# A change to a kernel

A Trainium2 kernel in raw Bass. Each change is traced through the code before it is run; then its result is given, and at the end why.

## The inputs

From the reference program:

~~~python
kernel_name = 'mk_adj_ffn_d1_adj_r2_c6b4ce'
_drawn_inputs = setup_inputs
def setup_inputs(seed: int=0):
    np.random.seed(seed)
    _w = jnp.asarray
    def _rec_inputs():
        import jax
        import jax.numpy as jnp
        _gk = jax.random.key(seed)
        x = -0.0002928 + 1 * jax.random.normal(jax.random.fold_in(_gk, 1), (32, 256, 128), jnp.float32)
        _a = jax.random.bernoulli(jax.random.fold_in(_gk, 2), 0.03125, (32, 256, 256))
        _a = jnp.logical_or(_a, jnp.swapaxes(_a, -1, -2))
        _a = jnp.logical_or(_a, jnp.eye(256, dtype=bool))
        _af = _a.astype(jnp.float32)
        adj = _af
        return (x, adj)
    x, adj = _rec_inputs()
    def _L0_gnn_setup():
        import jax, jax.numpy as jnp
        import numpy as np
        B, N, D_IN, D_OUT = (16, 512, 128, 128)
        NEG_INF = -9000000000000000.0
        LRELU_SLOPE = 0.2
        key = jax.random.key(seed)
        k1, k2, k3, k4 = jax.random.split(key, 4)
        x = jax.random.normal(k1, (B, N, D_IN), dtype=jnp.float32)
        adj_matrix = jax.random.randint(k2, (B, N, N), 0, 2).astype(jnp.float32)
        w_lim = float(np.sqrt(6.0 / (D_IN + D_OUT)))
        a_lim = float(np.sqrt(6.0 / (2 * D_OUT + 1)))
        W = jax.random.uniform(k3, (D_IN, D_OUT), minval=-w_lim, maxval=w_lim, dtype=jnp.float32)
        a = jax.random.uniform(k4, (2 * D_OUT, 1), minval=-a_lim, maxval=a_lim, dtype=jnp.float32)
        return {'x': x, 'adj_matrix': adj_matrix, 'W': W, 'a': a}
    _L0_gnn_all = _L0_gnn_setup()
    _L0_gnn_in = {k: v for k, v in _L0_gnn_all.items() if k in ('W', 'a')}
    del _L0_gnn_all
    def _L0_ffn_setup():
        import jax, jax.numpy as jnp
        import numpy as np
        TOP_K = 2
        key = jax.random.key(seed)
        ks = jax.random.split(key, 4)
        B, L, D, H, E = (8, 2048, 128, 512, 8)
        s = 0.02
        return {'x': jax.random.normal(ks[0], (B, L, D), jnp.float32), 'Wg': jax.random.normal(ks[1], (D, E), jnp.float32) * s, 'bg': jnp.zeros((E,), jnp.float32), 'W1': jax.random.normal(ks[2], (E, D, H), jnp.float32) * s, 'b1': jnp.zeros((E, H), jnp.float32), 'W2': jax.random.normal(ks[3], (E, H, D), jnp.float32) * s, 'b2': jnp.zeros((E, D), jnp.float32)}
    _L0_ffn_all = _L0_ffn_setup()
    _L0_ffn_in = {k: v for k, v in _L0_ffn_all.items() if k in ('Wg', 'bg', 'W1', 'b1', 'W2', 'b2')}
    del _L0_ffn_all
    return {'x': x, 'adj': adj, 'L0_gnn_W': _L0_gnn_in['W'], 'L0_gnn_a': _L0_gnn_in['a'], 'L0_ffn_Wg': _L0_ffn_in['Wg'], 'L0_ffn_bg': _L0_ffn_in['bg'], 'L0_ffn_W1': _L0_ffn_in['W1'], 'L0_ffn_b1': _L0_ffn_in['b1'], 'L0_ffn_W2': _L0_ffn_in['W2'], 'L0_ffn_b2': _L0_ffn_in['b2']}
def setup_inputs(seed=0):
    import zlib
    import numpy as np
    out = dict(_drawn_inputs(seed))
    spreads = {'L0_ffn_bg': (0.0, 0.1), 'L0_ffn_b1': (0.0, 0.494), 'L0_ffn_b2': (0.0, 0.1)}
    factors = {}
    for name, (base, spread) in spreads.items():
        noise = np.random.default_rng([zlib.crc32(name.encode()), seed]).standard_normal(out[name].shape)
        drawn = base * np.exp(spread * noise) if base else spread * noise
        out[name] = jnp.asarray(drawn.astype(out[name].dtype))
    for name, factor in factors.items():
        out[name] = (out[name] * factor).astype(out[name].dtype)
    return out
~~~

## The kernel

This version passes the check below. Parts that the changes do not touch are left out, as marked.

~~~python
from contextlib import ExitStack
import concourse.bass as bass
from concourse import mybir
F32 = mybir.dt.float32
F32R = mybir.dt.float32r
BF16 = mybir.dt.bfloat16
I32 = mybir.dt.int32
U32 = mybir.dt.uint32
ALU = mybir.AluOpType
ACT = mybir.ActivationFunctionType
AX = mybir.AxisListType
P = 128
G, N, D = 32, 256, 128
T = N // P
E, H, K = 8, 512, 2
C = H // P
TOK = G * N
TILES = TOK // P
ROW = D + 2
STRIDE = TOK + P
SLOTS = TOK * K // P + E
PAD_ROWS = (E) * P
XS_ROWS = E * STRIDE + PAD_ROWS
SKIP = TOK * K
NEG = -9000000000000000.0
SLOPE = 0.2
EPS = 1e-5
RB = 4
RING = 8
CH = 8
NCH = TILES // CH
SEMAPHORES = """
    consts_made ident_zero weights_in ffn_weights_in wt_ps wt_sb wa_ps wa_sb wrep_ready
    ln1_stats ln2_stats moments_ready log_ready root_ready newton1 newton2 rstd_ready
    shift_ready xhat_ready xhat_t_ps xhat_t_sb h_ps dst_ps h_sb dst_sb relu_sb
    mask_ready e_max negmax_ready p_ready rinv_ready p_t_ps p_t_sb attn_ps
    x1_ready rows_ready
    xn_t_ps xn_t_sb logits_ps logits_sb top_ready index_ready picks_ready gap_ready gap_exp
    gate_den gate_first gates_ready onehot_ready sel_ready count_ps pos_ready posmask_ready
    slots_ready base_ready dest_ready dest_moved base_init dest_init
    w1_hi w2_hi w1_lo w2_lo
    cnt_ready over_ready ntile_ready ntri_ready cumend_ready comp_ready eid_ready span_ready
    spanmul_ready rowsum_ready tab_f tab_ready pads_done dummy_done
    xt_ps xt_hi xt_lo up_ps biased gelu_done gt_ps gt_hi gt_lo down_ps y_half y_full y_scaled
    first_add second_add stored passed_pool passed_dve
""".split()
def build(nc, x, adj, W, a, Wg, bg, W1, b1, W2, b2, out):
    xs = nc.dram_tensor("routed_rows", (XS_ROWS, ROW), F32, kind="Internal").ap()
    ytok = nc.dram_tensor("expert_out", (K * TOK, D), F32, kind="Internal").ap()
    x_tiles = x.rearrange("g (t p) d -> p (g t) d", p=P)
    out_tiles = out.rearrange("g (t p) d -> p (g t) d", p=P)
    adj_tiles = adj.rearrange("g (t p) j -> g p t j", p=P)
    y_tiles = ytok.rearrange("(k n p) d -> k p n d", k=K, p=P)
    with ExitStack() as ctx:
        def sb(name, shape, dt=F32):
            return ctx.enter_context(nc.sbuf_tensor(name, shape, dt))
        s = {n: ctx.enter_context(nc.semaphore(n)) for n in SEMAPHORES}
        x_in = [ctx.enter_context(nc.semaphore(f"x_in{i}")) for i in range(2)]
        adj_in = [ctx.enter_context(nc.semaphore(f"adj_in{i}")) for i in range(2)]
        rows_sent = [ctx.enter_context(nc.semaphore(f"rows_sent{i}")) for i in range(RB)]
        tile_in = [ctx.enter_context(nc.semaphore(f"tile_in{i}")) for i in range(RING)]
        tile_out = [ctx.enter_context(nc.semaphore(f"tile_out{i}")) for i in range(RING)]
        y_in = [ctx.enter_context(nc.semaphore(f"y_in{i}")) for i in range(4)]
        bank = [ctx.enter_context(nc.psum_tensor(f"bank{i}", [P, 512], F32)) for i in range(8)]
        X = sb("X", [P, TILES, D])
        ident = sb("ident", [P, P])
        ident16 = sb("ident16", [P, P], BF16)
        tri = sb("tri", [P, P], BF16)
        ones = sb("ones", [P, P], BF16)
        iota_e = sb("iota_e", [P, E])
        Waug = sb("Waug", [P, D + 2])
        Wsb = sb("Wsb", [P, D])
        WT = sb("WT", [P, P])
        a_sb = sb("a_sb", [P, 2])
        wa2 = sb("wa2", [P, P])
        Wg_sb = sb("Wg_sb", [P, E])
        bg_rep = sb("bg_rep", [P, E])
        b1_rep = sb("b1_rep", [P, E, H])
        b2_rep = sb("b2_rep", [P, E, D])
# ... lines 80 to 82 left out
        W2hl = sb("W2hl", [P, E * C, 2, D], F32R)
        W1s = Wstage[:, 0, :]
        W2s = Wstage[:, 1, :].rearrange("p (b d) -> p b d", d=D)
        adj_sb = sb("adj_sb", [P, 2, T, N])
        stat = sb("stat", [P, 2, 2, T, 6])
# ... lines 88 to 135 left out
        def part(*shape):
            n = 1
            for d in shape:
                n *= d
            taken[0] += n
            names = "abc"[:len(shape)]
            return spare[:, taken[0] - n:taken[0]].rearrange(
                f"p ({' '.join(names)}) -> p {' '.join(names)}", **dict(zip(names, shape)))
# ... lines 144 to 156 left out
        def ready(eng, name, g):
            eng.wait_ge(s[name], g + 1)
        def freed(eng, name, g, depth=2):
            if not isinstance(g, int) or g >= depth:
                eng.wait_ge(s[name], g + 1 - depth)
        def alone(eng):
            eng.sem_inc(s["passed_pool" if eng is nc.gpsimd else "passed_dve"], 1)
        def steps_of(eng, start, count, unroll, lag, step, before=None):
            before = before or (lambda i: None)
            for i in range(start):
                if i % unroll == 0:
                    before(i)
                step(i, i % unroll)
            with eng.Fori(start, count - unroll + 1, unroll) as i0:
                before(i0)
                for j in range(unroll):
                    step(i0 + j, j)
            for i in range(count, count + lag):
                if i % unroll == 0:
                    before(i)
                step(i, i % unroll)
        def read_experts(eng, experts, first):
            def read(i):
                lo, hi = first, RING - 1
                if isinstance(i, int):
                    lo, hi = max(lo, -i), min(hi, SLOTS - i)
                _, values = nc.values_load_multi_w_load_instructions(
                    eid_i[0:1, bass.ds(i + lo, hi - lo)], engines=[eng.engine], min_val=0, max_val=E - 1,
                    skip_runtime_bounds_check_because="the table is made as a minimum with E - 1")
                for q in range(lo, hi):
                    experts[q] = values[q - lo]
            return read
        def on(i, lag, count):
            return not isinstance(i, int) or 0 <= i - lag < count
        def norms(u):
            if not isinstance(u, int):
                return slice(0, 2)
            return slice(0 if u < G else 1, 2 if u >= 4 else 1)
        LAST = 8
        AHEAD = 1
        FIRST = 12
        block = ctx.enter_context(nc.Block())
        @block.sync
        def _(sp):
            def load_x(g, b):
                freed(sp, "ln1_stats", g)
                sp.dma_start(X[:, bass.ds(g * T, T), :], x_tiles[:, bass.ds(g * T, T), :]).then_inc(x_in[b], 16)
            def load_adj(g, b):
                freed(sp, "mask_ready", g)
                sp.dma_start(adj_sb[:, b, :, :], adj_tiles[bass.ds(g, 1)].rearrange("o p t j -> (o p) t j")
                             ).then_inc(adj_in[b], 16)
            load_x(0, 0)
            sp.dma_start(Wsb[:], W).then_inc(s["weights_in"], 16)
            sp.dma_start(a_sb[:], a.rearrange("(k o) x -> o (k x)", k=2), allow_slow_non_contiguous=True).then_inc(s["weights_in"], 16)
            load_x(1, 1)
            sp.dma_start(Wg_sb[:], Wg).then_inc(s["weights_in"], 16)
            sp.dma_start(bg_rep[:], bg.rearrange("(o e) -> o e", o=1).to_broadcast([P, E])).then_inc(s["weights_in"], 16)
            load_adj(0, 0)
            load_adj(1, 1)
            for g in range(2, AHEAD + 2):
                load_x(g, g % 2)
            sp.dma_start(W1s.rearrange("p (e h) -> p e h", e=E), W1.rearrange("e d h -> d e h")).then_inc(s["ffn_weights_in"], 16)
            sp.dma_start(W2s, W2.rearrange("e (c p) d -> p (e c) d", p=P)).then_inc(s["ffn_weights_in"], 16)
            sp.dma_start(b1_rep[:].rearrange("p e h -> p (e h)"),
                         b1.rearrange("(o e) h -> o (e h)", o=1).to_broadcast([P, E * H])).then_inc(s["ffn_weights_in"], 16)
            sp.dma_start(b2_rep[:].rearrange("p e h -> p (e h)"),
                         b2.rearrange("(o e) h -> o (e h)", o=1).to_broadcast([P, E * D])).then_inc(s["ffn_weights_in"], 16)
            whole = (G - AHEAD) // 2 * 2
            with sp.Fori(2, whole - 1, 2) as g0:
                for b in range(2):
                    load_adj(g0 + b, b)
                    load_x(g0 + b + AHEAD, (b + AHEAD) % 2)
            for g in range(whole, G):
                load_adj(g, g % 2)
                if g + AHEAD < G:
                    load_x(g + AHEAD, (g + AHEAD) % 2)
            sp.wait_ge(s["consts_made"], 1)
            for t in range(E):
                sp.dma_start(xs[E * STRIDE + t * P:E * STRIDE + (t + 1) * P, :], pad_rows[:]).then_inc(s["pads_done"], 16)
            sp.wait_ge(s["tab_ready"], 1)
            for e in range(E):
                r = sp.value_load(base_i[0:1, e:e + 1], min_val=0, max_val=E * STRIDE - P)
                sp.dma_start(xs[bass.ds(r, P), :], pad_rows[:]).then_inc(s["pads_done"], 16)
            sp.wait_ge(s["pads_done"], 16 * 2 * E)
            for b in range(RB):
                sp.wait_ge(rows_sent[b], 16 * T * K * G // RB)
            def load_tile(i, b):
                r = sp.value_load(row_i[0:1, bass.ds(i, 1)], min_val=0, max_val=XS_ROWS - P)
                if not isinstance(i, int) or i >= RING:
                    sp.wait_ge(tile_out[b], (i - b) * 2)
                sp.dma_start(xt[:, b, :], xs[bass.ds(r, P), :]).then_inc(tile_in[b], 16)
            steps_of(sp, RING, SLOTS, RING, 0, load_tile)
            for b in range(RING):
                sp.wait_ge(tile_out[b], 16 * SLOTS // RING)
# ... lines 251 to 267 left out
        def _(pool):
# ... lines 269 to 274 left out
            pool.memset(low8[:], 0.0)
            pool.memset(rows[:], 0.0).then_inc(s["ident_zero"], 1)
            pool.wait_ge(s["ident_zero"], 1)
            pool.affine_select(out=ident[:], in_=ident[:], compare_op=ALU.not_equal, fill=1.0, base=0,
                               pattern=[[-1, P]], channel_multiplier=1)
# ... lines 280 to 293 left out
            pool.iota(dest[:], pattern=[[P, T], [TOK, K]], base=0, channel_multiplier=1,
                      allow_small_or_imprecise_dtypes=True).then_inc(s["consts_made"], 1)
            def send_rows(g, b):
                if not isinstance(g, int) or g >= RB:
# ... lines 298 to 304 left out
                pool.tensor_tensor(W1lo[:, bass.ds(g * P, P)], W1s[:, bass.ds(g * P, P)],
                                   W1hi[:, bass.ds(g * P, P)].bitcast(F32), ALU.subtract).then_inc(s["w1_lo"], 1)
                ready(pool, "w2_hi", g)
                alone(pool)
                pool.tensor_tensor(W2hl[:, bass.ds(g, 1), 1, :].rearrange("p o d -> p (o d)"),
                                   W2s[:, bass.ds(g, 1), :].rearrange("p o d -> p (o d)"),
                                   W2hl[:, bass.ds(g, 1), 0, :].rearrange("p o d -> p (o d)").bitcast(F32),
                                   ALU.subtract).then_inc(s["w2_lo"], 1)
                ready(pool, "dest_ready", g)
                alone(pool)
                pool.tensor_scalar(dest[:], dest[:], float(N), None, ALU.add).then_inc(s["dest_moved"], 1)
                ready(pool, "slots_ready", g)
                alone(pool)
                for t in range(T):
                    for k in range(K):
                        pool.indirect_dma_start(xs, bass.IndirectOffsetOnAxis(ap=slot[:, b, t, k:k + 1], axis=0),
                                                rows[:, b, t, k, :], None).then_inc(rows_sent[b], 16)
            pool.wait_ge(s["consts_made"], 1)
            steps_of(pool, RB, G, RB, 0, send_rows)
            def send_tile(i, b):
                ready(pool, "y_scaled", i)
                alone(pool)
                pool.indirect_dma_start(ytok, bass.IndirectOffsetOnAxis(ap=xt[:, b, D + 1:D + 2].bitcast(I32), axis=0),
                                        ys[:, b, :], None, bounds_check=SKIP - 1, oob_is_err=False
                                        ).then_inc(tile_out[b], 16)
            steps_of(pool, RING, SLOTS, RING, 0, send_tile)
        @block.tensor
        def _(pe):
            pe.wait_ge(s["consts_made"], 1)
            pe.wait_ge(s["weights_in"], 64)
            nc.tensor.transpose(bank[0][:, 0:P], Wsb[:], ident[:]).then_inc(s["wt_ps"], 1)
            pe.wait_ge(s["wt_sb"], 1)
            nc.tensor.matmul(bank[1][:, 0:2], WT[:], a_sb[:], start=True, stop=True).then_inc(s["wa_ps"], 1)
            pe.wait_ge(s["wrep_ready"], 3)
            def transpose_xhat(g, b):
                ready(pe, "xhat_ready", g)
                freed(pe, "xhat_t_sb", g, 1)
                for t in range(T):
                    m = nc.tensor.transpose(bank[0][:, t * P:(t + 1) * P], xhat[:, b, t, :], ident[:])
                m.then_inc(s["xhat_t_ps"], 1)
            def project(g, b):
                ready(pe, "xhat_t_sb", g)
                freed(pe, "h_sb", g, 1)
                for t in range(T):
                    m = nc.tensor.matmul(bank[1][:, t * (D + 2):(t + 1) * (D + 2)], xhatT[:, b, t * P:(t + 1) * P],
                                         Waug[:], start=True, stop=True)
                m.then_inc(s["h_ps"], 1)
                ready(pe, "mask_ready", g)
                freed(pe, "relu_sb", g, 1)
                for t in range(T):
                    nc.tensor.matmul(bank[2][:, t * N:(t + 1) * N], wa2[:], xhatT[:, b, :], start=True, stop=False)
                    m = nc.tensor.matmul(bank[2][:, t * N:(t + 1) * N], ident16[:], mask[:, b, t, :],
                                         start=False, stop=True)
                m.then_inc(s["dst_ps"], 1)
            def transpose_p(g, b):
                ready(pe, "p_ready", g)
                freed(pe, "p_t_sb", g, 1)
                for j in range(T):
                    for t in range(T):
                        m = nc.tensor.transpose(bank[3][:, j * N + t * P:j * N + (t + 1) * P],
                                                p_sb[:, b, t, j * P:(j + 1) * P], ident[:])
                m.then_inc(s["p_t_ps"], 1)
            def attend(g, b):
                ready(pe, "p_t_sb", g)
                freed(pe, "x1_ready", g, 1)
                for t in range(T):
                    for j in range(T):
                        m = nc.tensor.matmul(bank[4][:, t * D:(t + 1) * D], pT[:, b, j, t * P:(t + 1) * P],
                                             h_sb[:, b, j, 0:D], start=(j == 0), stop=(j == T - 1))
                m.then_inc(s["attn_ps"], 1)
            def transpose_xn(g, b, rb):
                ready(pe, "rows_ready", g)
                freed(pe, "xn_t_sb", g, 1)
                for t in range(T):
                    m = nc.tensor.transpose(bank[5][:, t * P:(t + 1) * P], rows[:, rb, t, 0, 0:D], ident[:])
                m.then_inc(s["xn_t_ps"], 1)
            def gate(g, b):
                ready(pe, "xn_t_sb", g)
                freed(pe, "logits_sb", g, 1)
                for t in range(T):
                    m = nc.tensor.matmul(bank[6][:, t * E:(t + 1) * E], xnT[:, b, t * P:(t + 1) * P], Wg_sb[:],
                                         start=True, stop=True)
                m.then_inc(s["logits_ps"], 1)
            def count(g, b):
                ready(pe, "sel_ready", g)
                freed(pe, "base_ready", g, 1)
                c = bank[7]
                nc.tensor.matmul(c[:, 0:E], tri[:], sel[:, b, 0, :], start=True, stop=True)
                nc.tensor.matmul(c[:, E:2 * E], tri[:], sel[:, b, 1, :], start=True, stop=False)
                nc.tensor.matmul(c[:, E:2 * E], ones[:], sel[:, b, 0, :], start=False, stop=True)
                nc.tensor.matmul(c[:, 2 * E:3 * E], ones[:], sel[:, b, 0, :], start=True, stop=False)
                nc.tensor.matmul(c[:, 2 * E:3 * E], ones[:], sel[:, b, 1, :], start=False, stop=True
                                 ).then_inc(s["count_ps"], 1)
            def first_layer(i, j):
                b = j % 2
                if on(i, 2, G):
                    transpose_xhat(i - 2, b)
                if on(i, 4, G):
                    transpose_p(i - 4, b)
                if on(i, 6, G):
                    transpose_xn(i - 6, b, (j - 6) % RB)
                if on(i, 4, G):
                    attend(i - 4, b)
                if on(i, 7, G):
                    count(i - 7, 1 - b)
                if on(i, 6, G):
                    gate(i - 6, b)
                if on(i, 2, G):
                    project(i - 2, b)
            steps_of(pe, FIRST, G, RB, LAST, first_layer)
            pe.wait_ge(s["tab_ready"], 1)
            pe.wait_ge(s["base_ready"], G)
            pe.wait_ge(s["w1_lo"], G)
            pe.wait_ge(s["w2_lo"], G)
            def turn_x(i, b, r):
                pe.wait_ge(tile_in[r], (i - r) * 2 + 16)
                freed(pe, "xt_lo", i)
                nc.tensor.transpose(bank[b][:, 0:P], xt[:, r, 0:D], ident[:]).then_inc(s["xt_ps"], 1)
            def up(i, b, e):
                ready(pe, "xt_lo", i)
                freed(pe, "biased", i)
                hi, lo = W1hi[:, bass.ds(e * H, H)], W1lo[:, bass.ds(e * H, H)]
                o = bank[2 + b]
                nc.tensor.matmul(o[:], xTh[:, b, :], hi, start=True, stop=False)
                nc.tensor.matmul(o[:], xTh[:, b, :], lo, start=False, stop=False)
                nc.tensor.matmul(o[:], xTl[:, b, :], hi, start=False, stop=True).then_inc(s["up_ps"], 1)
            def turn_g(i, b):
                ready(pe, "gelu_done", i)
                freed(pe, "gt_lo", i)
                for c in range(C):
                    m = nc.tensor.transpose(bank[4 + b][:, c * P:(c + 1) * P], g_sb[:, b, c * P:(c + 1) * P], ident[:])
                m.then_inc(s["gt_ps"], 1)
# ... lines 437 to 449 left out
            def expert_step(i, j):
                b = j % 2
                if on(i, 0, SLOTS):
                    turn_x(i, b, j)
                if on(i, 1, SLOTS):
                    up(i - 1, 1 - b, experts[j - 1])
                if on(i, 2, SLOTS):
                    turn_g(i - 2, b)
                if on(i, 3, SLOTS):
                    down(i - 3, 1 - b, experts[j - 3])
# ... lines 460 to 462 left out
        def _(act):
            nc.scalar.preload_act_table_set("natural_log_exp_and_others")
            act.wait_ge(s["wt_ps"], 1)
            nc.scalar.activation(WT[:], bank[0][:, 0:P], ACT.Copy).then_inc(s["wt_sb"], 1)
            def roots(u, b, step):
                n = norms(u)
                if step == 0:
                    ready(act, "moments_ready", u)
                    nc.scalar.activation(root[:, b, 0, n, :], mean_var[:, b, n, :, 1], ACT.Ln, bias=eps_t[:, 0:1]
                                         ).then_inc(s["log_ready"], 1)
                else:
                    ready(act, "log_ready", u)
                    nc.scalar.activation(root[:, b, 1, n, :], root[:, b, 0, n, :], ACT.Exp, scale=-0.5
                                         ).then_inc(s["root_ready"], 1)
            def norm1(g, b):
                ready(act, "shift_ready", g)
                freed(act, "xhat_t_ps", g)
                for t in range(T):
                    m = nc.scalar.activation(xhat[:, b, t, :], X[:, bass.ds(g * T + t, 1), :].rearrange("p o d -> p (o d)"),
                                             ACT.Identity, bias=shift[:, b, t:t + 1], scale=root[:, b, 2, 0, t:t + 1])
                m.then_inc(s["xhat_ready"], 1)
            def take_scores(g, b, step):
                if step == 1:
                    ready(act, "h_sb", g)
                    freed(act, "p_ready", g)
                    for t in range(T):
                        m = nc.scalar.activation(relu_sb[:, b, t, :], bank[2][:, t * N:(t + 1) * N], ACT.Relu,
                                                 bias=h_sb[:, b, t, D:D + 1], scale=1.0 - SLOPE)
                    m.then_inc(s["relu_sb"], 1)
                    return
                ready(act, "h_ps", g)
                freed(act, "attn_ps", g)
                nc.scalar.activation(h_sb[:, b, :, :].rearrange("p t d -> p (t d)"), bank[1][:, 0:T * (D + 2)],
                                     ACT.Copy).then_inc(s["h_sb"], 1)
                ready(act, "dst_ps", g)
                freed(act, "e_max", g)
                nc.scalar.activation(dst_sb[:, b, :, :].rearrange("p t n -> p (t n)"), bank[2][:], ACT.Copy, scale=SLOPE).then_inc(s["dst_sb"], 1)
            def exps(g, b, t):
                if t == 0:
                    ready(act, "negmax_ready", g)
                    freed(act, "p_t_ps", g)
                    freed(act, "rinv_ready", g)
                m = nc.scalar.activation(p_sb[:, b, t, :], relu_sb[:, b, t, :], ACT.Exp, bias=nmax[:, b, t:t + 1],
                                         accum_out=psums[:, b, t:t + 1])
                if t == T - 1:
                    m.then_inc(s["p_ready"], 1)
            def copy_out(g, b, ps, dst, src, done, user):
                ready(act, ps, g)
                freed(act, user, g)
                nc.scalar.activation(dst, src, ACT.Copy).then_inc(s[done], 1)
            def gate_exp(g, b):
                ready(act, "gap_ready", g)
                nc.scalar.activation(gap[:, b, 1, :], gap[:, b, 0, :], ACT.Exp).then_inc(s["gap_exp"], 1)
            def split_weights(g):
                if isinstance(g, int) and g == 0:
                    act.wait_ge(s["ffn_weights_in"], 64)
                nc.scalar.activation(W1hi[:, bass.ds(g * P, P)], W1s[:, bass.ds(g * P, P)], ACT.Copy
                                     ).then_inc(s["w1_hi"], 1)
                nc.scalar.activation(W2hl[:, bass.ds(g, 1), 0, :].rearrange("p o d -> p (o d)"),
                                     W2s[:, bass.ds(g, 1), :].rearrange("p o d -> p (o d)"), ACT.Copy
                                     ).then_inc(s["w2_hi"], 1)
            def first_layer(i, j):
                b = j % 2
                c = 1 - b
                if on(i, 3, G):
                    take_scores(i - 3, c, 0)
                if on(i, 1, G + 4):
                    roots(i - 1, c, 0)
                if on(i, 3, G):
                    take_scores(i - 3, c, 1)
                if on(i, 1, G + 4):
                    roots(i - 1, c, 1)
                if on(i, 2, G):
                    copy_out(i - 2, b, "xhat_t_ps", xhatT[:, b, :], bank[0][:, 0:N], "xhat_t_sb", "dst_ps")
                if on(i, 4, G):
                    copy_out(i - 4, b, "p_t_ps", pT[:, b, :, :].rearrange("p j n -> p (j n)"), bank[3][:],
                             "p_t_sb", "attn_ps")
                if on(i, 6, G):
                    copy_out(i - 6, b, "xn_t_ps", xnT[:, b, :], bank[5][:, 0:N], "xn_t_sb", "logits_ps")
                if on(i, 7, G):
                    gate_exp(i - 7, c)
                if on(i, 5, G):
                    split_weights(i - 5)
                if on(i, 1, G):
                    norm1(i - 1, c)
                if on(i, 3, G):
                    exps(i - 3, c, 0)
                    exps(i - 3, c, 1)
            steps_of(act, FIRST, G, 2, LAST, first_layer)
            def expert_step(i, j):
                b = j % 2
                if on(i, 0, SLOTS):
                    ready(act, "xt_ps", i)
                    freed(act, "up_ps", i)
                    nc.scalar.activation(xTh[:, b, :], bank[b][:, 0:P], ACT.Copy).then_inc(s["xt_hi"], 1)
                if on(i, 5, SLOTS):
                    n, r = i - 5, (j - 5) % RING
                    ready(act, "y_full", n)
                    if isinstance(i, int):
                        if n >= RING:
                            act.wait_ge(tile_out[r], n // RING * 16)
                    else:
                        act.wait_ge(tile_out[r], (i - j) * 2 - (0 if j >= 5 else 16))
                    nc.scalar.activation(ys[:, r, :], yb[:, 1 - b, :], ACT.Copy, scale=xt[:, r, D:D + 1]
                                         ).then_inc(s["y_scaled"], 1)
                if on(i, 2, SLOTS):
                    ready(act, "gt_ps", i - 2)
                    freed(act, "down_ps", i - 2)
                    nc.scalar.activation(gTh[:, b, :], bank[4 + b][:], ACT.Copy).then_inc(s["gt_hi"], 1)
                if on(i, 1, SLOTS):
                    ready(act, "biased", i - 1)
                    freed(act, "gt_ps", i - 1)
                    nc.scalar.activation(g_sb[:, 1 - b, :], hb[:, 1 - b, :], ACT.Gelu).then_inc(s["gelu_done"], 1)
            steps_of(act, 2 * RING, SLOTS, RING, 5, expert_step)
        @block.vector
        def _(dve):
            dve.wait_ge(s["consts_made"], 1)
            dve.tensor_copy(ident16[:], ident[:]).then_inc(s["wrep_ready"], 1)
            dve.tensor_copy(base[:], base0[:]).then_inc(s["base_init"], 1)
            dve.wait_ge(s["wa_ps"], 1)
            dve.tensor_scalar(Waug[:, D:D + 2], bank[1][:, 0:2], 1.0 - SLOPE, None, ALU.mult).then_inc(s["wrep_ready"], 1)
            dve.tensor_copy(Waug[:, 0:D], Wsb[:]).then_inc(s["wa_sb"], 1)
            dve.tensor_copy(wa2[:], bank[1][:, 1:2].to_broadcast([P, P])).then_inc(s["wrep_ready"], 1)
            dve.wait_ge(s["wa_sb"], 1)
            dve.wait_ge(s["base_init"], 1)
            def xg(g, t):
                return X[:, bass.ds(g * T + t, 1), :].rearrange("p o d -> p (o d)")
            def stats(g, b, norm, done, t):
                m = dve.bn_stats(stat[:, b, norm, t, :], xg(g, t))
                if t == T - 1:
                    m.then_inc(s[done], 1)
            def moments(i, b):
                n = norms(i)
                if n.start == 0:
                    ready(dve, "ln1_stats", i)
                if n.stop == 2:
                    ready(dve, "ln2_stats", i - 4)
                alone(dve)
                for q in range(n.start, n.stop):
                    for t in range(T):
                        m = dve.bn_aggr(mean_var[:, b, q, t, :], stat[:, b, q, t, :])
                m.then_inc(s["moments_ready"], 1)
            def newton(u, b, step):
                n = norms(u)
                src, dst, num, op, done, wait = [
                    (mean_var[:, b, n, :, 1], 2, EPS, ALU.add, "newton1", "root_ready"),
                    (root[:, b, 2, n, :], 3, -0.5, ALU.mult, "newton2", "newton1"),
                    (root[:, b, 3, n, :], 2, 1.5, ALU.add, "rstd_ready", "newton2")][step]
                ready(dve, wait, u)
                dve.scalar_tensor_tensor(out=root[:, b, dst, n, :], in0=src, scalar=num, in1=root[:, b, 1, n, :],
                                         op0=op, op1=ALU.mult).then_inc(s[done], 1)
            def make_shift(g, b):
                ready(dve, "rstd_ready", g)
                dve.scalar_tensor_tensor(out=shift[:, b, :], in0=mean_var[:, b, 0, :, 0], scalar=-1.0,
                                         in1=root[:, b, 2, 0, :], op0=ALU.mult, op1=ALU.mult
                                         ).then_inc(s["shift_ready"], 1)
            def norm2(g, rb, t, u):
# ... lines 620 to 625 left out
                if t == T - 1:
                    m.then_inc(s["rows_ready"], 1)
            def make_mask(g, b):
                dve.wait_ge(adj_in[b], (g - b) * 8 + 16)
                freed(dve, "dst_ps", g)
                dve.tensor_scalar(mask[:, b, :, :], adj_sb[:, b, :, :], 0.0, NEG / SLOPE, ALU.is_le, ALU.mult
                                  ).then_inc(s["mask_ready"], 1)
            def row_maxima(g, b):
                ready(dve, "relu_sb", g)
                ready(dve, "dst_sb", g)
                alone(dve)
                for t in range(T):
                    m = dve.tensor_tensor_reduce(relu_sb[:, b, t, :], relu_sb[:, b, t, :], dst_sb[:, b, t, :],
                                                 1.0, -3.0e38, ALU.add, ALU.max, emax[:, b, t:t + 1])
                m.then_inc(s["e_max"], 1)
            def negate_max(g, b):
                ready(dve, "e_max", g)
                dve.tensor_scalar(nmax[:, b, :], emax[:, b, :], -1.0, None, ALU.mult).then_inc(s["negmax_ready"], 1)
            def invert_sums(g, b):
                ready(dve, "p_ready", g)
                dve.reciprocal(rinv[:, b, :], psums[:, b, :]).then_inc(s["rinv_ready"], 1)
            def residual(g, b, t):
                if t == 0:
                    ready(dve, "rinv_ready", g)
                    ready(dve, "attn_ps", g)
                m = dve.scalar_tensor_tensor(out=xg(g, t), in0=bank[4][:, t * D:(t + 1) * D],
                                             scalar=rinv[:, b, t:t + 1], in1=xg(g, t), op0=ALU.mult, op1=ALU.add)
                if t == T - 1:
                    m.then_inc(s["x1_ready"], 1)
            def add_gate_bias(g, b):
                ready(dve, "logits_ps", g)
                dve.tensor_tensor(lg[:, b, :, :], bank[6][:, 0:T * E].rearrange("p (t e) -> p t e", t=T),
                                  bg_rep[:].rearrange("p (x e) -> p x e", x=1).to_broadcast([P, T, E]), ALU.add
                                  ).then_inc(s["logits_sb"], 1)
            def top_values(g, b):
                ready(dve, "logits_sb", g)
                alone(dve)
                for t in range(T):
                    m = dve.max(top[:, b, t, :], lg[:, b, t, :])
                m.then_inc(s["top_ready"], 1)
            def top_indices(g, b):
                ready(dve, "top_ready", g)
                alone(dve)
                dve.tensor_tensor(gap[:, b, 0, :], top[:, b, :, 1], top[:, b, :, 0], ALU.subtract
                                  ).then_inc(s["gap_ready"], 1)
                for t in range(T):
                    m = dve.max_index(topi[:, b, t, :], top[:, b, t, :], lg[:, b, t, :])
                m.then_inc(s["index_ready"], 1)
            def copy_picks(g, b):
                ready(dve, "index_ready", g)
                dve.tensor_copy(pick[:, b, :, :], topi[:, b, :, 0:K]).then_inc(s["picks_ready"], 1)
            def one_hot(g, b):
                ready(dve, "picks_ready", g)
                dve.tensor_tensor(hot[:, b, :, :, :].rearrange("p t k e -> p (t k) e"),
                                  iota_e[:].rearrange("p (x e) -> p x e", x=1).to_broadcast([P, T * K, E]),
                                  pick[:, b, :, :].rearrange("p t (k x) -> p (t k) x", x=1).to_broadcast([P, T * K, E]),
                                  ALU.is_equal).then_inc(s["onehot_ready"], 1)
            def select(g, b):
                ready(dve, "onehot_ready", g)
                freed(dve, "count_ps", g)
                dve.tensor_tensor(sel[:, b, :, :], hot[:, b, :, 0, :], hot[:, b, :, 1, :], ALU.add
                                  ).then_inc(s["sel_ready"], 1)
            def gates(g, b, rb, step):
                if step == 0:
                    ready(dve, "gap_exp", g)
                    dve.tensor_scalar(gap[:, b, 2, :], gap[:, b, 1, :], 1.0, None, ALU.add).then_inc(s["gate_den"], 1)
                if step == 1:
                    ready(dve, "gate_den", g)
                    dve.reciprocal(rows[:, rb, :, 0, D], gap[:, b, 2, :]).then_inc(s["gate_first"], 1)
                if step == 2:
                    ready(dve, "gate_first", g)
                    dve.tensor_tensor(rows[:, rb, :, 1, D], rows[:, rb, :, 0, D], gap[:, b, 1, :], ALU.mult
                                      ).then_inc(s["gates_ready"], 1)
# ... lines 699 to 719 left out
            def first_layer(i, j):
# ... lines 721 to 745 left out
                if route_on:
                    one_hot(i - 7, c)
                if roots_on:
                    newton(i - 1, c, 2)
                if route_on:
                    select(i - 7, c)
                if place_on:
                    place(i - 8, b, r8, 2)
                if norm_on:
                    make_shift(i - 1, c)
                if score_on:
                    row_maxima(i - 3, c)
                if route_on:
                    gates(i - 7, c, r7, 0)
                if score_on:
                    negate_max(i - 3, c)
                if sum_on:
                    invert_sums(i - 4, b)
                if route_on:
                    gates(i - 7, c, r7, 1)
                if sum_on:
                    residual(i - 4, b, 0)
                if route_on:
                    gates(i - 7, c, r7, 2)
                if sum_on:
                    residual(i - 4, b, 1)
                if on(i, 0, G):
                    dve.wait_ge(x_in[b], (i - b) * 8 + 16)
                    alone(dve)
                    stats(i, b, 0, "ln1_stats", 0)
                    stats(i, b, 0, "ln1_stats", 1)
                if sum_on:
                    ready(dve, "x1_ready", i - 4)
                    alone(dve)
                    stats(i - 4, b, 1, "ln2_stats", 0)
                    stats(i - 4, b, 1, "ln2_stats", 1)
                if norm_on:
                    make_mask(i - 1, c)
                if on(i, 0, G + 4):
                    moments(i, b)
            steps_of(dve, FIRST, G, RB, LAST, first_layer)
            dve.wait_ge(s["base_ready"], G)
            dve.tensor_tensor(cnt[:], base[0:1, :], base0[0:1, :], ALU.subtract).then_inc(s["cnt_ready"], 1)
            dve.tensor_copy(base_i[:], base[0:1, :]).then_inc(s["tab_f"], 1)
            dve.wait_ge(s["cnt_ready"], 1)
            dve.tensor_tensor(over[:], cnt[:].rearrange("o (e x) -> o e x", x=1).to_broadcast([1, E, TILES]),
                              edge[:].rearrange("o (x n) -> o x n", x=1).to_broadcast([1, E, TILES]),
                              ALU.is_gt).then_inc(s["over_ready"], 1)
            dve.wait_ge(s["over_ready"], 1)
            dve.tensor_reduce(ntile[:], over[:], AX.X, ALU.add).then_inc(s["ntile_ready"], 1)
            dve.wait_ge(s["ntile_ready"], 1)
            dve.tensor_tensor(ntri[:], low8[:], ntile[:].rearrange("o (x e) -> o x e", x=1).to_broadcast([1, E, E]),
                              ALU.mult).then_inc(s["ntri_ready"], 1)
            dve.tensor_scalar(span[:], ntile[:], -float(P), float(STRIDE), ALU.mult, ALU.add
# ... lines 800 to 802 left out
            dve.wait_ge(s["cumend_ready"], 1)
            dve.tensor_tensor(comp[:], tile_no[:].rearrange("o (n x) -> o n x", x=1).to_broadcast([1, SLOTS, E]),
                              cumend[:].rearrange("o (x e) -> o x e", x=1).to_broadcast([1, SLOTS, E]),
                              ALU.is_ge).then_inc(s["comp_ready"], 1)
            dve.wait_ge(s["comp_ready"], 1)
            dve.wait_ge(s["span_ready"], 1)
            dve.tensor_reduce(eid[:], comp[:], AX.X, ALU.add).then_inc(s["eid_ready"], 1)
            dve.tensor_tensor(compm[:], comp[:], span[:].rearrange("o (x e) -> o x e", x=1).to_broadcast([1, SLOTS, E]),
                              ALU.mult).then_inc(s["spanmul_ready"], 1)
            dve.wait_ge(s["spanmul_ready"], 1)
            dve.tensor_reduce(rowsum[:], compm[:], AX.X, ALU.add).then_inc(s["rowsum_ready"], 1)
            dve.wait_ge(s["eid_ready"], 1)
            dve.tensor_scalar(eid_i[:, 0:SLOTS], eid[:], float(E - 1), None, ALU.min).then_inc(s["tab_f"], 1)
            dve.wait_ge(s["rowsum_ready"], 1)
            dve.tensor_tensor(row_i[:, 0:SLOTS], rowsum[:], row0[:], ALU.add).then_inc(s["tab_f"], 1)
            dve.wait_ge(s["tab_f"], 3)
            dve.nop().then_inc(s["tab_ready"], 1)
            def expert_step(i, j):
                b = j % 2
                if on(i, 3, SLOTS):
                    ready(dve, "gt_hi", i - 3)
                    dve.tensor_tensor(gTl[:, 1 - b, :], bank[5 - b][:], gTh[:, 1 - b, :].bitcast(F32), ALU.subtract
                                      ).then_inc(s["gt_lo"], 1)
                if on(i, 0, SLOTS):
                    ready(dve, "xt_hi", i)
                    dve.tensor_tensor(xTl[:, b, :], bank[b][:, 0:P], xTh[:, b, :].bitcast(F32), ALU.subtract
                                      ).then_inc(s["xt_lo"], 1)
                if on(i, 1, SLOTS):
                    n, q, e = i - 1, 1 - b, experts[j - 1]
                    ready(dve, "up_ps", n)
                    freed(dve, "gelu_done", n)
                    dve.tensor_tensor(hb[:, q, :], bank[2 + q][:],
                                      b1_rep[:, bass.ds(e, 1), :].rearrange("p o h -> p (o h)"), ALU.add
                                      ).then_inc(s["biased"], 1)
                if on(i, 4, SLOTS):
                    n, e = i - 4, experts[j - 4]
                    ready(dve, "down_ps", n)
                    dve.tensor_tensor(ya[:, b, :], bank[6 + b][:, 0:D],
                                      b2_rep[:, bass.ds(e, 1), :].rearrange("p o h -> p (o h)"), ALU.add
                                      ).then_inc(s["y_half"], 1)
                    ready(dve, "y_half", n)
                    freed(dve, "y_scaled", n)
                    dve.tensor_tensor(yb[:, b, :], bank[6 + b][:, D:2 * D], ya[:, b, :], ALU.add
                                      ).then_inc(s["y_full"], 1)
# ... lines 847 to 855 left out
_INS = ['x', 'adj', 'L0_gnn_W', 'L0_gnn_a', 'L0_ffn_Wg', 'L0_ffn_bg', 'L0_ffn_W1', 'L0_ffn_b1', 'L0_ffn_W2', 'L0_ffn_b2']
def kernel(**inputs):
# ... lines 858 to 863 left out
    for name in _INS:
        v = _np.ascontiguousarray(inputs[name])
        arrays[f"in_{name}_dram"] = v
        args.append(nc.dram_tensor(f"in_{name}_dram", v.shape, _mybir.dt.from_np(v.dtype), kind="ExternalInput").ap())
    args.append(nc.dram_tensor("out_dram", (G, N, D), _mybir.dt.float32, kind="ExternalOutput").ap())
# ... lines 869 to 872 left out
~~~

## The check

Each version is built for the chip and then run in the instruction-level simulator with its race detector on. The run must end, and the outputs must be finite and agree with the reference within bounds. A version can fail by a data race, a semaphore race, a deadlock, NaN or inf, wrong values, a read of memory that it has not written, or a refusal by the build. The simulator fills memory that was never written with NaN and refuses most reads of bytes that still belong to an earlier tile. The race detector takes semaphore waits and drains, with what follows from them, as order. Queue order serves between TensorE's matmuls and transposes, except in the row-tile case below; on another engine it does not order a compute instruction's write after an earlier compute instruction's read, whatever the distance. It also counts as data races, when nothing orders them, two engines on one PSUM bank and 32-partition quadrant, reads included; two matmuls from different row tiles of one tiling mode into one bank and quadrant; and two Pool instructions in which different Q7 cores both read or both write the same 16 partitions, the cores being counted from each operand's start partition. A wait on an engine's compute instruction covers its earlier compute instructions. Most reads of SBUF or PSUM bytes last written under another tensor's name are refused, padding included.

## Change 1, to the kernel above

~~~diff
--- before.py
+++ after.py
@@ -30,7 +30,7 @@
 CH = 8
 NCH = TILES // CH
 SEMAPHORES = """
-    consts_made ident_zero weights_in ffn_weights_in wt_ps wt_sb wa_ps wa_sb wrep_ready
+    consts_made ident_zero small_in biases_in wt_ps wt_sb wa_ps wa_sb wrep_ready
     ln1_stats ln2_stats moments_ready log_ready root_ready newton1 newton2 rstd_ready
     shift_ready xhat_ready xhat_t_ps xhat_t_sb h_ps dst_ps h_sb dst_sb relu_sb
     mask_ready e_max negmax_ready p_ready rinv_ready p_t_ps p_t_sb attn_ps
@@ -50,6 +50,7 @@
     x_tiles = x.rearrange("g (t p) d -> p (g t) d", p=P)
     out_tiles = out.rearrange("g (t p) d -> p (g t) d", p=P)
     adj_tiles = adj.rearrange("g (t p) j -> g p t j", p=P)
+    W2_chunks = W2.rearrange("e (c p) d -> p (e c) d", p=P)
     y_tiles = ytok.rearrange("(k n p) d -> k p n d", k=K, p=P)
     with ExitStack() as ctx:
         def sb(name, shape, dt=F32):
@@ -57,6 +58,7 @@
         s = {n: ctx.enter_context(nc.semaphore(n)) for n in SEMAPHORES}
         x_in = [ctx.enter_context(nc.semaphore(f"x_in{i}")) for i in range(2)]
         adj_in = [ctx.enter_context(nc.semaphore(f"adj_in{i}")) for i in range(2)]
+        weights_in = [ctx.enter_context(nc.semaphore(f"weights_in{i}")) for i in range(2)]
         rows_sent = [ctx.enter_context(nc.semaphore(f"rows_sent{i}")) for i in range(RB)]
         tile_in = [ctx.enter_context(nc.semaphore(f"tile_in{i}")) for i in range(RING)]
         tile_out = [ctx.enter_context(nc.semaphore(f"tile_out{i}")) for i in range(RING)]
@@ -193,7 +195,6 @@
                 return slice(0, 2)
             return slice(0 if u < G else 1, 2 if u >= 4 else 1)
         LAST = 8
-        AHEAD = 1
         FIRST = 12
         block = ctx.enter_context(nc.Block())
         @block.sync
@@ -205,31 +206,35 @@
                 freed(sp, "mask_ready", g)
                 sp.dma_start(adj_sb[:, b, :, :], adj_tiles[bass.ds(g, 1)].rearrange("o p t j -> (o p) t j")
                              ).then_inc(adj_in[b], 16)
+            def load_weights(g, e, c):
+                freed(sp, "w2_hi", g)
+                sp.dma_start(W1s[:, bass.ds(g * P, P)],
+                             W1[bass.ds(e, 1), :, c * P:(c + 1) * P].rearrange("o d h -> (o d) h")
+                             ).then_inc(weights_in[c % 2], 16)
+                sp.dma_start(W2s[:, bass.ds(g, 1), :], W2_chunks[:, bass.ds(g, 1), :]).then_inc(weights_in[c % 2], 16)
             load_x(0, 0)
-            sp.dma_start(Wsb[:], W).then_inc(s["weights_in"], 16)
-            sp.dma_start(a_sb[:], a.rearrange("(k o) x -> o (k x)", k=2), allow_slow_non_contiguous=True).then_inc(s["weights_in"], 16)
+            sp.dma_start(Wsb[:], W).then_inc(s["small_in"], 16)
+            sp.dma_start(a_sb[:], a.rearrange("(k o) x -> o (k x)", k=2), allow_slow_non_contiguous=True).then_inc(s["small_in"], 16)
             load_x(1, 1)
-            sp.dma_start(Wg_sb[:], Wg).then_inc(s["weights_in"], 16)
-            sp.dma_start(bg_rep[:], bg.rearrange("(o e) -> o e", o=1).to_broadcast([P, E])).then_inc(s["weights_in"], 16)
-            load_adj(0, 0)
-            load_adj(1, 1)
-            for g in range(2, AHEAD + 2):
-                load_x(g, g % 2)
-            sp.dma_start(W1s.rearrange("p (e h) -> p e h", e=E), W1.rearrange("e d h -> d e h")).then_inc(s["ffn_weights_in"], 16)
-            sp.dma_start(W2s, W2.rearrange("e (c p) d -> p (e c) d", p=P)).then_inc(s["ffn_weights_in"], 16)
+            sp.dma_start(Wg_sb[:], Wg).then_inc(s["small_in"], 16)
+            sp.dma_start(bg_rep[:], bg.rearrange("(o e) -> o e", o=1).to_broadcast([P, E])).then_inc(s["small_in"], 16)
+            def load_graph(g, e, c):
+                load_adj(g, c % 2)
+                if not isinstance(g, int) or g >= 1 and g + 1 < G:
+                    load_x(g + 1, (c + 1) % 2)
+                load_weights(g, e, c)
+            for g in range(C):
+                load_graph(g, 0, g)
+            assert G == E * C
+            with sp.Fori(1, E - 1) as e:
+                for c in range(C):
+                    load_graph(e * C + c, e, c)
+            for g in range(G - C, G):
+                load_graph(g, E - 1, g % C)
             sp.dma_start(b1_rep[:].rearrange("p e h -> p (e h)"),
-                         b1.rearrange("(o e) h -> o (e h)", o=1).to_broadcast([P, E * H])).then_inc(s["ffn_weights_in"], 16)
+                         b1.rearrange("(o e) h -> o (e h)", o=1).to_broadcast([P, E * H])).then_inc(s["biases_in"], 16)
             sp.dma_start(b2_rep[:].rearrange("p e h -> p (e h)"),
-                         b2.rearrange("(o e) h -> o (e h)", o=1).to_broadcast([P, E * D])).then_inc(s["ffn_weights_in"], 16)
-            whole = (G - AHEAD) // 2 * 2
-            with sp.Fori(2, whole - 1, 2) as g0:
-                for b in range(2):
-                    load_adj(g0 + b, b)
-                    load_x(g0 + b + AHEAD, (b + AHEAD) % 2)
-            for g in range(whole, G):
-                load_adj(g, g % 2)
-                if g + AHEAD < G:
-                    load_x(g + AHEAD, (g + AHEAD) % 2)
+                         b2.rearrange("(o e) h -> o (e h)", o=1).to_broadcast([P, E * D])).then_inc(s["biases_in"], 16)
             sp.wait_ge(s["consts_made"], 1)
             for t in range(E):
                 sp.dma_start(xs[E * STRIDE + t * P:E * STRIDE + (t + 1) * P, :], pad_rows[:]).then_inc(s["pads_done"], 16)
@@ -331,7 +336,7 @@
         @block.tensor
         def _(pe):
             pe.wait_ge(s["consts_made"], 1)
-            pe.wait_ge(s["weights_in"], 64)
+            pe.wait_ge(s["small_in"], 64)
             nc.tensor.transpose(bank[0][:, 0:P], Wsb[:], ident[:]).then_inc(s["wt_ps"], 1)
             pe.wait_ge(s["wt_sb"], 1)
             nc.tensor.matmul(bank[1][:, 0:2], WT[:], a_sb[:], start=True, stop=True).then_inc(s["wa_ps"], 1)
@@ -405,12 +410,12 @@
                     transpose_xn(i - 6, b, (j - 6) % RB)
                 if on(i, 4, G):
                     attend(i - 4, b)
-                if on(i, 7, G):
-                    count(i - 7, 1 - b)
                 if on(i, 6, G):
                     gate(i - 6, b)
                 if on(i, 2, G):
                     project(i - 2, b)
+                if on(i, 7, G):
+                    count(i - 7, 1 - b)
             steps_of(pe, FIRST, G, RB, LAST, first_layer)
             pe.wait_ge(s["tab_ready"], 1)
             pe.wait_ge(s["base_ready"], G)
@@ -513,9 +518,8 @@
             def gate_exp(g, b):
                 ready(act, "gap_ready", g)
                 nc.scalar.activation(gap[:, b, 1, :], gap[:, b, 0, :], ACT.Exp).then_inc(s["gap_exp"], 1)
-            def split_weights(g):
-                if isinstance(g, int) and g == 0:
-                    act.wait_ge(s["ffn_weights_in"], 64)
+            def split_weights(g, b):
+                act.wait_ge(weights_in[b], (g - b) * 16 + 32)
                 nc.scalar.activation(W1hi[:, bass.ds(g * P, P)], W1s[:, bass.ds(g * P, P)], ACT.Copy
                                      ).then_inc(s["w1_hi"], 1)
                 nc.scalar.activation(W2hl[:, bass.ds(g, 1), 0, :].rearrange("p o d -> p (o d)"),
@@ -528,10 +532,10 @@
                     take_scores(i - 3, c, 0)
                 if on(i, 1, G + 4):
                     roots(i - 1, c, 0)
+                if on(i, 1, G + 4):
+                    roots(i - 1, c, 1)
                 if on(i, 3, G):
                     take_scores(i - 3, c, 1)
-                if on(i, 1, G + 4):
-                    roots(i - 1, c, 1)
                 if on(i, 2, G):
                     copy_out(i - 2, b, "xhat_t_ps", xhatT[:, b, :], bank[0][:, 0:N], "xhat_t_sb", "dst_ps")
                 if on(i, 4, G):
@@ -542,7 +546,7 @@
                 if on(i, 7, G):
                     gate_exp(i - 7, c)
                 if on(i, 5, G):
-                    split_weights(i - 5)
+                    split_weights(i - 5, c)
                 if on(i, 1, G):
                     norm1(i - 1, c)
                 if on(i, 3, G):
@@ -755,10 +759,16 @@
                     make_shift(i - 1, c)
                 if score_on:
                     row_maxima(i - 3, c)
+                if on(i, 0, G):
+                    dve.wait_ge(x_in[b], (i - b) * 8 + 16)
+                    alone(dve)
+                    stats(i, b, 0, "ln1_stats", 0)
+                if score_on:
+                    negate_max(i - 3, c)
+                if on(i, 0, G):
+                    stats(i, b, 0, "ln1_stats", 1)
                 if route_on:
                     gates(i - 7, c, r7, 0)
-                if score_on:
-                    negate_max(i - 3, c)
                 if sum_on:
                     invert_sums(i - 4, b)
                 if route_on:
@@ -769,18 +779,13 @@
                     gates(i - 7, c, r7, 2)
                 if sum_on:
                     residual(i - 4, b, 1)
-                if on(i, 0, G):
-                    dve.wait_ge(x_in[b], (i - b) * 8 + 16)
-                    alone(dve)
-                    stats(i, b, 0, "ln1_stats", 0)
-                    stats(i, b, 0, "ln1_stats", 1)
+                if norm_on:
+                    make_mask(i - 1, c)
                 if sum_on:
                     ready(dve, "x1_ready", i - 4)
                     alone(dve)
                     stats(i - 4, b, 1, "ln2_stats", 0)
                     stats(i - 4, b, 1, "ln2_stats", 1)
-                if norm_on:
-                    make_mask(i - 1, c)
                 if on(i, 0, G + 4):
                     moments(i, b)
             steps_of(dve, FIRST, G, RB, LAST, first_layer)
@@ -817,6 +822,7 @@
             dve.tensor_tensor(row_i[:, 0:SLOTS], rowsum[:], row0[:], ALU.add).then_inc(s["tab_f"], 1)
             dve.wait_ge(s["tab_f"], 3)
             dve.nop().then_inc(s["tab_ready"], 1)
+            dve.wait_ge(s["biases_in"], 32)
             def expert_step(i, j):
                 b = j % 2
                 if on(i, 3, SLOTS):
~~~

### Trace

1. Hunks in diff order.
   - Semaphores: `weights_in`, `ffn_weights_in` become `small_in`, `biases_in`, plus a pair `weights_in[0..1]`. `W2_chunks` is a DRAM view. `AHEAD` goes.
   - SP: new `load_weights(g, e, c)` loads one 128-column block of `W1s` and one block of `W2s` per graph, behind `freed(sp, "w2_hi", g)`. `load_graph` issues adj g, x g+1, weights g, over graphs 0..3, a `Fori` over e, then 28..31. Biases load last.
   - PE: waits `small_in` 64; `count` (bank 7) moves after `gate` and `project`.
   - ACT: `split_weights(g, b)` waits `weights_in[b]`; `roots` step 1 moves ahead of `take_scores` step 1; the call passes `c`.
   - DVE: the `ln1_stats` group moves up with `negate_max` between its halves; `make_mask` moves before the ln2 stats; a wait on `biases_in` 32 comes before the expert phase.

2. Loop coverage. `Fori(1, E - 1)` with an exclusive end, as `steps_of` uses it (`count - unroll + 1`), gives e = 1..6, so g = 4..27. With 0..3 before and 28..31 after, all 32 graphs are covered. In the last group `g % C` is 0..3, right because 28 is a multiple of 4. Block g of `W1s` starts at column g*128 = e*512 + c*128, which is W1[e, :, c*128..], matching the old layout. `W2_chunks[:, g]` is the same (e c) index as before. x loads: 0 and 1 up front, 2 from graph 1, up to 31 from graph 30; graph 31 loads none because g + 1 < G fails.

3. Values on `weights_in`. Two DMAs add 32 per graph. For g = 0 the wait is 32; for g = 2, b = 0 it is 2*16+32 = 64; for g = 31, b = 1 it is 30*16+32 = 512 = 16 graphs of 32. In ACT, graph i-5 has parity 1 - b = c, so the passed index is right. Could graph g+2's increments fill graph g's wait? The load of g+2 waits `w2_hi >= g+1`, the split of g, which itself follows the wait for g. The count is clean, and both transfers are covered by the full total.

4. The gate that cleans that count is a new blocking wait in the middle of SP's queue. When is it satisfied? `freed(sp, "w2_hi", g)` with g = 0, 1 does not wait. With g = 2 it waits `w2_hi >= 2 + 1 - 2 = 1`, the first `split_weights`. ACT calls `split_weights(i - 5, c)`, so graph 0 is split in ACT step i = 5.

5. SP in order: x0, two small loads, x1, the other two small loads; graph 0: adj0, weights0 (`g >= 1` is false, so no x); graph 1: adj1, x2, weights1; graph 2: adj2 (`mask_ready >= 1`), x3 (`ln1_stats >= 2`), weights2 blocked at `w2_hi >= 1`. Graph 3, holding adj3 and x4, lies behind it. Thus only x0..x3 have been issued while SP waits.

6. Can ACT reach the split in step 5 with only x0..x3? The order in ACT step 5 is `take_scores(2, c, 0)`, `roots(4, c, 0)`, `roots(4, c, 1)`, `take_scores(2, c, 1)`, the `copy_out` calls, then `split_weights(0, c)`. `on(5, 1, G + 4)` holds, so `roots(4, ..., 0)` runs first and does `ready(act, "moments_ready", 4)`, hence `moments_ready >= 5`.

7. Who supplies the fifth `moments_ready`? Only DVE's `moments`, once per step, at the end of `first_layer`; the fifth is in step 4. Within step 4, `on(i, 0, G)` gives `dve.wait_ge(x_in[b], (i - b) * 8 + 16)` with i = 4, b = 0: 48. `x_in[0]` receives 16 each from x0, x2, x4. With x4 unissued it stands at 32. DVE stops there, and even without that position `moments(4)` needs `ln1_stats >= 5`, whose fifth increment is the stats of graph 4.

8. Is there a side exit? Is x4 loaded anywhere else? The old `load_x` lines for 2.. are gone, and `load_x(g + 1)` at g = 3 is its only issue. Is `w2_hi` raised elsewhere? Among printed lines only `split_weights` does so. Omitted DVE lines of `first_layer` set flags and earlier calls; they cannot remove the printed x_in wait or make ACT's split earlier. ACT is one instruction stream, so its split is not issued ahead of a blocked `roots`. The cycle is closed: SP weights2 needs ACT split 0; ACT needs moments 4; DVE needs x4; SP issues x4 after weights2.

9. Compare the removed queue: its SP waits were `ln1_stats` and `mask_ready`, both of DVE steps at most one or two back, so x4 was never held behind an ACT step 5 product. Omitted ones cannot matter here.

10. Other moves, up to the stop. ACT `roots` step 1 waits only `log_ready`, produced just before it by ACT itself; no new cross wait arises. DVE stats(i) overwrites `stat[:, b, 0]` read by `moments(i-2)`; the newton waits on `root_ready` for i-1 earlier in the step follow `moments_ready` of i-1, so those reads are ordered before it. `negate_max` between the halves has its own `e_max` wait, and the ln1 increment is only on t = 1. `make_mask` keeps `adj_in` and `dst_ps` waits; loads of `adj_sb` wait on `mask_ready`.

11. PE `count` touches bank 7 alone with its own waits, and first runs at step 7, beyond the stop. `b1_rep` and `b2_rep` get the new `biases_in` 32 wait on DVE, the only printed reader. `W1s` and `W2s` blocks are disjoint per graph; ACT reads them after the full count, and Pool after `w1_hi`/`w2_hi`, so no early race appears. The new DMA slices are plain HBM to SBUF with matching 128x128 shapes on both sides.

12. Weighing: the weight count, slices, and moved calls show no earlier fault. The cycle of step 8 depends on no timing; it occurs on every schedule in the unrolled prologue at graph 2. The forecast is a hang, with SP on `w2_hi`, DVE on `x_in[0]`, ACT on `moments_ready`.

Verdict before the run: it deadlocks (chance of passing: 3 in 100).

### Result

The version deadlocked.

~~~text
DeadlockException: Deadlock detected!
simulate(): machine quiescent with 9 timeline(s) still parked — deadlock:
  Core 0: SP waits for ACT, ACT waits for DVE, DVE waits for SP.
  The program has branches, so an instruction said to be still to come may never run.
  Core 0: SP is stuck at I-71 (DMACopy, kernel.py:211): w2_hi (Sem160) is 0 and must be >= 1. ACT I-2966 (Activation, kernel.py:525) would add 1, but comes 15 instructions after I-2943, where ACT is stuck; 13 more instructions would add to it.
  Core 0: ACT is stuck at I-2943 (Activation, kernel.py:510): negmax_ready (Sem128) is 1 and must be >= 2. DVE I-3912 (TensorScalarPtr, kernel.py:647) would add 1, but comes 2 instructions after I-3909, where DVE is stuck; 14 more instructions would add to it.
  Core 0: DVE is stuck at I-3909 (EventSemaphore, just before kernel.py:595): x_in0 (Sem195) is 32 and must be >= 48. SP I-76 (DMACopy, kernel.py:204) would add 16, but comes 3 instructions after I-71, where SP is stuck; 3 more instructions would add to it.
  Core 0: PL is stuck at I-788 (EventSemaphore, just before kernel.py:310): w1_hi (Sem159) is 0 and must be >= 1. ACT I-2965 (Activation, kernel.py:523) would add 1, but comes 14 instructions after I-2943, where ACT is stuck; 13 more instructions would add to it.
  Core 0: PE is stuck at I-1290 (EventSemaphore, just before kernel.py:369): p_ready (Sem129) is 1 and must be >= 2. ACT I-2944 (Activation, kernel.py:510) would add 1, but comes 1 instruction after I-2943, where ACT is stuc
~~~

## Trying a fix

Step 8's cycle: SP I-71 at `w2_hi` 0, x_in0 32 of 48. ACT parks one step sooner than forecast, on `negmax_ready` 1 of 2, behind DVE's moved `stats`. The repair must delay that gate yet keep `weights_in` counts ordered: four semaphores, depth `C`, ACT unrolled to match.

~~~diff
--- before.py
+++ after.py
@@ -59,5 +59,5 @@
         x_in = [ctx.enter_context(nc.semaphore(f"x_in{i}")) for i in range(2)]
         adj_in = [ctx.enter_context(nc.semaphore(f"adj_in{i}")) for i in range(2)]
-        weights_in = [ctx.enter_context(nc.semaphore(f"weights_in{i}")) for i in range(2)]
+        weights_in = [ctx.enter_context(nc.semaphore(f"weights_in{i}")) for i in range(C)]
         rows_sent = [ctx.enter_context(nc.semaphore(f"rows_sent{i}")) for i in range(RB)]
         tile_in = [ctx.enter_context(nc.semaphore(f"tile_in{i}")) for i in range(RING)]
@@ -208,9 +208,9 @@
                              ).then_inc(adj_in[b], 16)
             def load_weights(g, e, c):
-                freed(sp, "w2_hi", g)
+                freed(sp, "w2_hi", g, C)
                 sp.dma_start(W1s[:, bass.ds(g * P, P)],
                              W1[bass.ds(e, 1), :, c * P:(c + 1) * P].rearrange("o d h -> (o d) h")
-                             ).then_inc(weights_in[c % 2], 16)
-                sp.dma_start(W2s[:, bass.ds(g, 1), :], W2_chunks[:, bass.ds(g, 1), :]).then_inc(weights_in[c % 2], 16)
+                             ).then_inc(weights_in[c], 16)
+                sp.dma_start(W2s[:, bass.ds(g, 1), :], W2_chunks[:, bass.ds(g, 1), :]).then_inc(weights_in[c], 16)
             load_x(0, 0)
             sp.dma_start(Wsb[:], W).then_inc(s["small_in"], 16)
@@ -520,5 +520,5 @@
                 nc.scalar.activation(gap[:, b, 1, :], gap[:, b, 0, :], ACT.Exp).then_inc(s["gap_exp"], 1)
             def split_weights(g, b):
-                act.wait_ge(weights_in[b], (g - b) * 16 + 32)
+                act.wait_ge(weights_in[b], (g - b) * 8 + 32)
                 nc.scalar.activation(W1hi[:, bass.ds(g * P, P)], W1s[:, bass.ds(g * P, P)], ACT.Copy
                                      ).then_inc(s["w1_hi"], 1)
@@ -547,5 +547,5 @@
                     gate_exp(i - 7, c)
                 if on(i, 5, G):
-                    split_weights(i - 5, c)
+                    split_weights(i - 5, (j - 5) % C)
                 if on(i, 1, G):
                     norm1(i - 1, c)
@@ -553,5 +553,5 @@
                     exps(i - 3, c, 0)
                     exps(i - 3, c, 1)
-            steps_of(act, FIRST, G, 2, LAST, first_layer)
+            steps_of(act, FIRST, G, C, LAST, first_layer)
             def expert_step(i, j):
                 b = j % 2
~~~

The load of graph g now waits for split g-4, in ACT step g+1, when x g+1 and adj g are already issued, so the cycle opens. Each semaphore gains 32 per four graphs, hence (g - b) * 8 + 32, and its next increments follow the wait. ACT's loop from 12 still ends at 31. Two semaphores more and a longer loop body bring small risk; faults beyond step 4, or in lines left out, may still show. Chance of passing: 85 in 100.

The patched version passed the check.

The run confirms that the deeper wait opens the cycle and that the new counts and longer ACT loop pass together; it proves no hunk alone, and the patched version was not run on a chip. The patch cures the fault. It gives up no part of the change: `weights_in` still orders each block, for two more semaphores and a longer loop body. Issuing each weight load one graph later in `load_graph` is another possible place, not run.

## Why change 1 failed

The deciding rule comes from the code: each engine's stream stops at an unmet wait, so a load behind it cannot supply what the awaited engine needs. Before the change, SP loaded all FFN weights without waiting for a split, so no graph load stood behind such a wait. A chip would hang too; the Trainium skill's page on debugging hangs names unsatisfiable semaphore waits as a usual cause.

The trace in hindsight. The cycle was found by steps 4 to 8. Step 12 is false in "ACT on `moments_ready`": ACT parks one step earlier, in `exps`. Step 6 rightly gives the need for `moments_ready >= 5`, but ACT never gets to it. Step 10 saw `negate_max` between the stats halves and checked only its `e_max` wait, missing that it now follows the `x_in` wait. The deadlock report bears out what step 8 says of SP and DVE: nothing in the left-out lines supplied x4 or `w2_hi`. The patched version passed with the moved calls in place, so none of them needed undoing.

To carry over. When a shared issuing queue gets a new wait, whether it guards a buffer or, as here, blocks that no later weight load reuses and only a semaphore's count, check which later loads fall behind it and whether the instruction that meets the wait needs one of them, directly or through another engine. For a compute call that a change puts behind a DMA wait, also list who waits on its result.
